# A change to a kernel

A Trainium2 kernel in Tile. Each change is traced through the code before it is run; then its result is given, and at the end why.

## The inputs

From the reference program:

~~~python
kernel_name = 'mk_cond_resid_d1_seqx_r2_855ae6'
def setup_inputs(seed: int=0):
    np.random.seed(seed)
    _w = jnp.asarray
    def _rec_inputs():
        import jax
        import jax.numpy as jnp
        _rk = jax.random.key(seed)
        x = -0.000125 + 0.9999 * jax.random.normal(jax.random.fold_in(_rk, 1), (8, 512, 1024), jnp.float32)
        _lenS = 512 - jax.random.randint(jax.random.fold_in(_rk, 7), (8,), 0, max(1, 512 // 4) + 1, jnp.int32)
        _lenS2 = 512 - jax.random.randint(jax.random.fold_in(_rk, 8), (8,), 0, max(1, 512 // 4) + 1, jnp.int32)
        cond_2048 = 7.82532e-05 + 0.0100527 * jax.random.normal(jax.random.fold_in(_rk, 11), (8, 1024), jnp.float32)
        return (x, cond_2048)
    x, cond_2048 = _rec_inputs()
    def _L0_cond_setup():
        import jax, jax.numpy as jnp
        import numpy as np
        NUM_BLOCKS = 8
        NUM_LAYERS = 4
        EPS = 1e-06
        key = jax.random.key(seed)
        ks = jax.random.split(key, 6)
        B, S, H = (4, 2048, 1024)
        inputs = jax.random.normal(ks[0], (B, S, H), dtype=jnp.float32)
        query_vectors = jax.random.normal(ks[1], (NUM_LAYERS, H), dtype=jnp.float32) * 0.01
        lim = float(np.sqrt(6.0 / (H + H)))
        Wk = jax.random.uniform(ks[2], (H, H), minval=-lim, maxval=lim, dtype=jnp.float32)
        Wo = jax.random.uniform(ks[3], (H, H), minval=-lim, maxval=lim, dtype=jnp.float32)
        rms_weight = jnp.ones((H,), dtype=jnp.float32)
        ln_gamma = jnp.ones((H,), dtype=jnp.float32)
        ln_beta = jnp.zeros((H,), dtype=jnp.float32)
        return {'inputs': inputs, 'layer_idx': 1, 'rms_weight': rms_weight, 'query_vectors': query_vectors, 'Wk': Wk, 'Wo': Wo, 'ln_gamma': ln_gamma, 'ln_beta': ln_beta}
    _L0_cond_all = _L0_cond_setup()
    _L0_cond_in = {k: v for k, v in _L0_cond_all.items() if k in ('rms_weight', 'Wk', 'Wo', 'ln_gamma', 'ln_beta')}
    del _L0_cond_all
    return {'x': x, 'cond_2048': cond_2048, 'L0_cond_rms_weight': _L0_cond_in['rms_weight'], 'L0_cond_Wk': _L0_cond_in['Wk'], 'L0_cond_Wo': _L0_cond_in['Wo'], 'L0_cond_ln_gamma': _L0_cond_in['ln_gamma'], 'L0_cond_ln_beta': _L0_cond_in['ln_beta']}
~~~

## The kernel

This version passes the check below. Parts that the changes do not touch are left out, as marked.

~~~python
from contextlib import ExitStack
import concourse.bass as bass
import concourse.tile as tile
from concourse import mybir
from concourse._compat import with_exitstack
F32 = mybir.dt.float32
BF16 = mybir.dt.bfloat16
AF = mybir.ActivationFunctionType
ALU = mybir.AluOpType
AX = mybir.AxisListType
P = 128
EPS = 1e-6
BIG = 1e30
LAYER = 1
NBLK = 8
GROUPS = (2, 2, 4)
SLOTS = {"x": 13, "A": 2, "big": 3, "s": 2, "lt": 2, "pr": 1, "tab": 2, "blkT": 1,
         "bss": 1, "sm": 1, "sk": 1, "sum": 8, }
LOADS = "w00 w01 x00 x01 x02 x03 w02 w03 w10 w11 w12 w13"
WARM = 12
FORMS = "eyy"
STATS = "D" * 16
SUMS = "GVPGPPVVGGGGVVPP"
FILL = (90.0, 0.7)
KINDS = "A" * 16 + "AAAD" * 4
UNITS = [[(2, "P")] * 2, [(2, "P")] * 2, [(2, "P")] * 4]
LAT = 0.15
EARLY = 0.3
ATT = (1000, 44, 60, 76)
PITCH = 2.45
class Buf:
    def __init__(self, fam, shape, dtype, name, turn=None):
        self.fam, self.shape, self.dtype, self.name, self.turn = fam, shape, dtype, name, turn
        self.users, self.slot, self.t = [], None, None
class Step:
    def __init__(self, name, eng, dur, fn, after, bufs, early, tail):
        self.name, self.eng, self.dur, self.fn = name, eng, dur, fn
        self.after, self.bufs, self.early, self.tail = list(after), list(bufs), early, tail
        self.next, self.due, self.start, self.end, self.fix, self.cap = [], 1e9, None, None, None, 1e9
class Plan:
    def __init__(self, slots):
        self.steps, self.slots = [], dict(slots)
    def add(self, name, eng, dur, fn, after=(), bufs=(), early=0.0, tail=0.0):
        s = Step(name, eng, dur, fn, [a for a in after if a is not None], bufs, early, tail)
        for a in s.after:
            a.next.append(s)
        for b in s.bufs:
            b.users.append(s)
        self.steps.append(s)
        return s
    def order(self):
# ... lines 52 to 58 left out
        left = {}
        ready = [s for s in self.steps if not waiting[s]]
        at = {s: 0.0 for s in ready}
        running, done, now = [], [], 0.0
# ... lines 63 to 66 left out
        def fits(s):
            need = {}
            for b in s.bufs:
                if b.slot is None:
                    need[b.fam] = need.get(b.fam, 0) + 1
                    if b.turn is not None and b.turn > min(turns[b.fam]):
                        return False
            return all(len(room[f]) >= n for f, n in need.items())
        while len(done) < len(self.steps):
# ... lines 76 to 82 left out
            while moved:
                moved = False
                for e in free:
# ... lines 86 to 102 left out
                    s.start, s.end = now, now + s.dur
                    free[e] = s.end
                    running.append(s)
                    done.append(s)
                    moved = True
                    for n in s.next:
                        waiting[n] -= 1
                        lag = 0.05 if n.eng == e and e != "SP" else LAT + s.tail
                        at[n] = max(at.get(n, 0.0), s.end + lag)
                        if not waiting[n]:
                            ready.append(n)
            later = [t for t in free.values() if t > now + 1e-9] + [at[s] for s in ready if at[s] > now + 1e-9]
# ... lines 115 to 132 left out
):
    nc = tc.nc
    B, S, H = x.shape
    HC = H // P
    QU = H // 4
    HF = QU // 2
    RT = 2
    VEC = 2
    assert sum(GROUPS) == B
    const = ctx.enter_context(tc.tile_pool(name="const", bufs=1))
    flow = ctx.enter_context(tc.tile_pool(name="flow", bufs=1))
    ps = ctx.enter_context(tc.tile_pool(name="ps", bufs=1, space=bass.MemoryType.PSUM))
    ctx.enter_context(tc.manual_schedule())
    plan = Plan(SLOTS)
    def flat(t):
        return t.rearrange("p a b -> p (a b)")
    def buf(fam, shape, name, dtype=F32, turn=None):
        return Buf(fam, shape, dtype, name, turn)
    def T(b):
        if b.t is None:
            pool = ps if b.fam in ("big", "s") else flow
            b.t = pool.tile(b.shape, b.dtype, tag=f"{b.fam}_{b.slot}", name=b.name)
        return b.t
    def fixed(shape, name, dtype=F32):
        return const.tile(shape, dtype, tag=name, name=name)
    xf = x.rearrange("b s h -> (b s) h")
    of = out.rearrange("b s h -> (b s) h")
    groups, at = [], 0
    for n, g in enumerate(GROUPS):
        lo, hi = at * S, (at + g) * S
# ... lines 163 to 169 left out
    GR, BR = 30, 31
    ident = fixed([P, P], "ident")
    diag4 = fixed([P, 32], "diag4")
    gbq = fixed([P, QU], "gbq")
    qw = fixed([P, QU], "qw")
    gam = fixed([P, H], "gam")
    junk = fixed([P, H], "junk", BF16)
    eps_t = fixed([P, 1], "eps_t")
    half_t = fixed([P, 4 * RT], "half_t")
    dots = [G for G in groups if FORMS[G["n"]] == "e"]
    gamq = {g == 4: fixed([P, QU], f"gamq{g}") for g in {G["g"] for G in dots}}
    own = {g: fixed([P, g], f"own{g}") for g in {G["g"] for G in dots}}
    for G in dots:
        G["xs"] = fixed([P, G["rows"], 4], f"xs{G['n']}")
        G["pst"] = fixed([P, 2], f"pst{G['n']}")
    bnt = fixed([P, 2, 6], "bnt")
    junkd = fixed([P, H], "junkd", BF16)
    pickgb = fixed([P, 2, P], "pickgb") if 4 in sizes else None
    b_v = Buf("A", [P, 4, QU], F32, "wq")
    b_w = Buf("A", [P, 6, P], F32, "wide")
    wq = lambda i: T(b_v)[:, i, :]
    blk = {g: fixed([P, 32], f"blk{g}") for g in sizes}
    direct = sorted({G["g"] for G in groups if not G["n"] or G in dots})
    spread = {g: fixed([P, 4, P], f"spread{g}") for g in direct}
    band = {g: fixed([P, P], f"band{g}") for g in sorted({G["g"] for G in groups[1:] if G not in dots})}
    pick = {g: fixed([P, 2, P], f"pick{g}") for g in sizes}
    far = {g: fixed([P, 32], f"far{g}") for g in sizes}
    stat = {
# ... lines 198 to 200 left out
    wkT = fixed([P, HC, H], "wkT")
    woT = fixed([P, HC, H], "woT")
    pool = nc.gpsimd
    def keep(v, pattern, base, mult, op=ALU.is_ge, fill=0.0):
        pool.affine_select(out=v, in_=v, pattern=pattern, compare_op=op, fill=fill, base=base, channel_multiplier=mult)
    def within(v, steps, base, width, fill=0.0):
        keep(v, steps, base, 1, fill=fill)
        keep(v, [[-s, n] for s, n in steps], width - 1 - base, -1, fill=fill)
    def spots(v, pattern, base, fill=1.0):
        keep(v, pattern, base, 1, ALU.not_equal, fill)
    def c_first():
        pool.memset(T(b_v), 0.0)
        pool.memset(gbq, 0.0)
        pool.memset(ident, 0.0)
        spots(ident, [[-1, P]], 0)
    def c_blk(g):
        pool.memset(blk[g], 1.0)
        within(blk[g], [[-16 // g, 32]], 0, 16 // g)
    def c_small():
        pool.memset(eps_t, EPS)
        pool.memset(half_t, -0.5)
        pool.memset(diag4, 0.0)
        for j in range(4):
            spots(diag4, [[-1, 32]], -32 * j)
        pool.memset(T(b_w), 0.0)
        for i, base in ((4, 0), (5, -GR)):
            spots(T(b_w)[:, i, :].rearrange("p (j m) -> p j m", j=4), [[-32, 4], [0, 32]], base)
        spots(T(b_w)[:, 0:4, :], [[-32, 4], [0, P]], -GR)
    def c_far(g):
        pool.memset(far[g], 0.0)
        for j in range(4):
            lo = far[g][32 * j : 32 * j + 32, : NBLK * g].rearrange("p (b n) -> p b n", n=NBLK)
            within(lo, [[-8, g], [0, NBLK]], 0, 8, fill=-BIG)
    def c_spread(g):
        pool.memset(spread[g], 1.0)
        within(spread[g].rearrange("p j (m i) -> p j m i", m=g), [[-32, 4], [-8, g], [0, P // g]], 0, 8)
    def c_band(g):
        pool.memset(band[g], 0.0)
        for h in range(2):
            lo = band[g][32 * h : 32 * h + 32].rearrange("p (m i) -> p m i", m=g)
            spots(lo, [[-1, g], [0, P // g]], -VEC)
    def c_pick(g):
        pool.memset(pick[g], 0.0)
        for k in range(2):
            v = pick[g][:, k, :].rearrange("p (r i m) -> p r i m", r=2, i=2)
            u = v[:, :, :, VEC : VEC + g]
            pool.memset(u, 1.0)
            within(u, [[0, 2], [-64, 2], [-8, g]], -32 * k, 8)
            if g == 4:
                pool.memset(pickgb[:, k, :], 0.0)
                v = pickgb[:, k, :].rearrange("p (r i m) -> p r i m", r=2, i=2)
            spots(v[:, :, :, 0:1], [[0, 2], [-64, 2], [0, 1]], -32 * k - GR, fill=-1.0 / H)
            spots(v[:, :, :, 1:2], [[0, 2], [-64, 2], [0, 1]], -32 * k - BR)
    def c_stat(form, g):
        if form == "e":
            pool.memset(own[g], 1.0)
            within(own[g], [[-(P // g), g]], 0, P // g)
        for t in stat[form, g]:
            pool.memset(t, 0.0)
            pool.memset(t[:, :, :, 1:2], 1.0)
            if form == "y":
                v = t[:, :, :, VEC : VEC + g]
                pool.memset(v, -1.0)
                within(v, [[0, RT], [0, 2], [-(P // g), g]], 0, P // g)
    first = plan.add("c_first", "POOL", 1.0, c_first, bufs=[b_v])
    c_b = {g: plan.add(f"c_blk{g}", "POOL", 0.5, lambda g=g: c_blk(g)) for g in sizes}
    small = plan.add("c_small", "POOL", 3.0, c_small, bufs=[b_w])
    c_f = {g: plan.add(f"c_far{g}", "POOL", 1.5, lambda g=g: c_far(g)) for g in sizes}
    c_p = {g: plan.add(f"c_pick{g}", "POOL", 1.5, lambda g=g: c_pick(g)) for g in sizes}
    c_sp = {g: plan.add(f"c_spread{g}", "POOL", 2.0, lambda g=g: c_spread(g)) for g in spread}
    c_bd = {g: plan.add(f"c_band{g}", "POOL", 0.6, lambda g=g: c_band(g)) for g in band}
    c_st = {k: plan.add(f"c_stat{k[0]}{k[1]}", "POOL", 1.2, lambda k=k: c_stat(*k)) for k in stat}
    def quarters(v):
        return v.rearrange("(j k) -> j k", j=4)
    def rows(t, k):
        return t.rearrange("(j m) c -> m j c", m=32)[k]
    def load_vectors():
        nc.scalar.dma_start(out=rows(wq(0), 0), in_=quarters(cond[LAYER]))
        nc.scalar.dma_start(out=rows(wq(1), 0), in_=quarters(rms_w))
        nc.scalar.dma_start(out=rows(gbq, GR), in_=quarters(gamma))
        nc.scalar.dma_start(out=rows(gbq, BR), in_=quarters(beta))
        nc.scalar.preload_act_table_set("natural_log_exp_and_others")
    vec = plan.add("vec", "ACT", 3.0, load_vectors, [first], [b_v], tail=2.0)
    rate = 2.45
    stage, xt = {}, {}
    loads = [(c[0], int(c[1]), int(c[2])) for c in LOADS.split()]
    loads += [("x", G["n"], t) for G in groups[1:] for t in range(G["rows"] // RT)]
    prev = None
    for kind, n, t in loads:
# ... lines 290 to 292 left out
        else:
            src = groups[n]["x_v"][t]
        prev = plan.add(
            f"ld_{kind}{n}_{t}", "SP", rate + (3.6 if prev is None else 0), lambda b=b, src=src: nc.sync.dma_start(out=T(b), in_=src),
            [], [b], tail=1.8,
        )
        prev.fix = len(xt) + len(stage) - 1000
# ... lines 300 to 303 left out
    qw_ok = plan.add("qw", "DVE", 0.4, lambda: nc.vector.tensor_copy(qw, T(b_q)), [s], [b_q])
    b_g = buf("big", [P, 4, QU], "pgam")
    def spread_gamma():
        for j in range(4):
            nc.tensor.matmul(T(b_g)[:, j, :], T(b_w)[:, j, :], gbq, start=True, stop=True)
    s = plan.add("pgam", "PE", 2.6, spread_gamma, [vec, small], [b_g, b_w])
    gam_ok = plan.add("gam", "ACT", 1.05, lambda: nc.scalar.copy(gam, flat(T(b_g))), [s], [b_g])
# ... lines 311 to 316 left out
        def gamq_ends():
            for j in range(4):
                keep(gamq[False][32 * j : 32 * j + 32, :], [[0, QU]], GR - 1, -1, fill=1.0)
        gamq_ok[False] = plan.add("gamq1", "POOL", 1.6, gamq_ends, [gamq_ok[False]])
    b_u = buf("big", [P, 4, P], "unread")
    def warm():
        for i in range(WARM):
            nc.tensor.matmul(T(b_u)[:, i % 4, :], ident, ident, start=True, stop=True)
# ... lines 325 to 327 left out
    def turn(which, s):
        sb, ld = stage[which, s]
        wT = (wkT, woT)[which].rearrange("p c (q f k) -> p c q f k", q=4, f=2)
        parts = []
        for h4 in range(2):
            pt = buf("big", [P, 4, RT * P], f"pt{which}_{s}_{h4}")
            def go(h4=h4, pt=pt):
                for c in range(4):
                    for r in range(RT):
                        nc.tensor.transpose(
                            T(pt)[:, c, r * P : (r + 1) * P], T(sb)[:, r, bass.ts(4 * h4 + c, P)], ident
                        )
            def evac(h4=h4, pt=pt):
                dst = wT[:, 4 * h4 : 4 * h4 + 4, 2 * (s % 2) : 2 * (s % 2) + 2, s // 2, :]
                src = T(pt).rearrange("p c (r k) -> p c r k", r=RT)
                (nc.scalar.copy if h4 == 0 else nc.vector.tensor_copy)(dst, src)
            a = plan.add(f"tr{which}_{s}_{h4}", "PE", 1.04, go, [ld, first], [sb, pt])
            parts.append(plan.add(
                f"ev{which}_{s}_{h4}", ("ACT", "DVE")[h4], (1.0, 1.2)[h4], evac, [a], [pt]
            ))
        turned[which, s] = parts
    for which in range(2):
        for s in range(4):
# ... lines 351 to 353 left out
    def attention(G):
        n, g, early = G["n"], G["g"], 2.0
        NB = NBLK * g
        def add(*a, **k):
            st = plan.add(*a, early=EARLY, **k)
            st.cap = ATT[n]
            return st
# ... lines 361 to 363 left out
        for t in range(nt):
# ... lines 365 to 368 left out
            if how != "P":
                src = buf("A", [P, H], f"two{n}_{t}")
                def both(xb=xb, src=src, e=pool if how == "G" else nc.vector):
                    e.tensor_tensor(T(src), T(xb)[:, 0, :], T(xb)[:, 1, :], ALU.add)
                ld = add(f"two{n}_{t}", "POOL" if how == "G" else "DVE", 2.37 if how == "G" else 1.15, both, [ld], [xb, src])
                parts = [lambda src=src: T(src)]
            def sums(t=t, parts=parts):
                for r, part in enumerate(parts):
                    for j in range(4):
                        nc.tensor.matmul(
                            T(bs)[32 * j : 32 * j + 32, :], blk[g], part()[:, bass.ts(j, QU)],
                            start=(t == 0 and r == 0), stop=(t == nt - 1 and r == len(parts) - 1),
                        )
            last = add(f"bs{n}_{t}", "PE", 0.525 * len(parts), sums, [ld, c_b[g], last], [bs, src])
        bss = buf("bss", [P, QU], f"bss{n}")
        a = add(f"bss{n}", "ACT", 0.4, lambda: nc.scalar.copy(T(bss), T(bs)), [last], [bs, bss])
        pblk = buf("s", [P, 2, P], f"pblk{n}")
        def to_columns():
            for c in range(2):
                nc.tensor.transpose(T(pblk)[:, c, :], T(bss)[:, bass.ts(c, P)], ident)
# ... lines 389 to 393 left out
        )
        def product(dst, wT, qs, lo, hi, cs=(0, HC)):
            for c in range(*cs):
                for j in qs:
                    nc.tensor.matmul(
                        dst[32 * j : 32 * j + 32, lo:hi], T(blkT)[:, c % 2, c // 2, :],
                        wT[:, c, j * QU + lo : j * QU + hi], start=(c == 0), stop=(c == HC - 1),
                    )
        keys = buf("s", [P, QU], f"keys{n}")
# ... lines 403 to 406 left out
        for i, (lo, hi, cs, need) in enumerate(parts):
# ... lines 408 to 412 left out
        sm = buf("sm", [P, 68], f"sm{n}")
        sk = buf("sk", [P, 2], f"sk{n}")
# ... lines 415 to 422 left out
        a2 = add(
            f"kq{n}", "DVE", 0.55,
            lambda: nc.vector.scalar_tensor_tensor(
                junkd[:, :QU], T(keys), 1.0, qw, ALU.mult, ALU.mult, accum_out=T(sk)[:, 0:1]
            ), [k, qw_ok], [keys, sk],
        )
        pc = buf("s", [P, 4, 32], f"pc{n}")
        row = lambda i: T(pc)[:, i, :NB]
        one = lambda i: T(pc)[:, 3, i : i + 1]
        def over_partitions():
            nc.tensor.matmul(row(0), ss().to_broadcast([P, P]), diag4[:, :NB], start=True, stop=True)
            nc.tensor.matmul(row(1), T(sk)[:, 0:1].to_broadcast([P, P]), diag4[:, :NB], start=True, stop=False)
            nc.tensor.matmul(row(1), ident, far[g][:, :NB], start=False, stop=True)
        pc_ok = add(f"pc{n}", "PE", 0.82, over_partitions, [a1, a2, small, c_f[g]], [pc, sm, sk])
        G["pc_ok"] = pc_ok
        def rms():
            nc.scalar.activation(lv(), row(0), AF.Ln, bias=eps_t, scale=1.0 / H)
            nc.scalar.activation(rk(), lv(), AF.Exp, scale=-0.5)
        a = add(f"rk{n}", "ACT", 0.5, rms, [pc_ok], [pc, sm])
        def scores():
            nc.vector.scalar_tensor_tensor(row(2), row(1), -1.0, rk(), ALU.mult, ALU.mult)
            nc.vector.tensor_reduce(T(sk)[:, 0:1], row(2), AX.X, ALU.min)
# ... lines 445 to 450 left out
        def weights():
            nc.vector.reciprocal(one(17), one(16))
            nc.vector.scalar_tensor_tensor(
                row(1), row(0), one(17), diag4[:, :NB], ALU.mult, ALU.mult, accum_out=wc()
            )
        w_ok = add(f"wt{n}", "DVE", 0.5, weights, [a], [pc, sk])
        V = buf("s", [P, QU], f"V{n}")
        pr = buf("pr", [P, QU], f"pr{n}")
        pb = buf("big", [P, 4, QU], f"pb{n}")
        ptab = buf("s", [P, 2, QU], f"ptab{n}")
        tab = buf("tab", [P, 2 * QU], f"tab{n}")
        G["pb"], G["tab"] = pb, tab
        def scaled(lo, hi):
            if g == 4:
                nc.vector.tensor_scalar(T(pr)[:, lo:hi], T(V)[:, lo:hi], wc(), None, ALU.mult)
            else:
                nc.vector.scalar_tensor_tensor(
                    T(pr)[:, lo:hi], T(V)[:, lo:hi], wc(), gbq[:, lo:hi], ALU.mult, ALU.add
                )
        def spread_out(lo, hi):
            for j in range(4):
                nc.tensor.matmul(T(pb)[:, j, lo:hi], spread[g][:, j, :], T(pr)[:, lo:hi], start=True, stop=True)
        def spread_tab():
            for h in range(2):
                r = slice(32 * h, 32 * h + 32)
                nc.tensor.matmul(flat(T(pb)[:, 2 * h : 2 * h + 2, :]), band[g][r, :], T(tab)[r, :], start=True, stop=True)
# ... lines 477 to 500 left out
        if G in dots:
            rows_of = buf("bss", [P, QU], f"prg{n}")
            c = add(
                f"prg{n}", "POOL", 0.65, lambda: pool.tensor_tensor(T(rows_of), T(pr), gamq[g == 4], ALU.mult),
                [c, gamq_ok[g == 4]], [rows_of, pr],
            )
        def table():
            for k in range(2):
                nc.tensor.matmul(T(ptab)[:, k, :], pick[g][:, k, :], T(rows_of), start=True, stop=g < 4)
                if g == 4:
                    nc.tensor.matmul(T(ptab)[:, k, :], pickgb[:, k, :], gbq, start=False, stop=True)
        a = add(f"ptab{n}", "PE", 1.05 if g < 4 else 2.0, table, [c, c_p[g]], [ptab, rows_of])
        G["tab_ok"] = add(f"tab{n}", "ACT", 0.6, lambda: nc.scalar.copy(T(tab), flat(T(ptab))), [a], [ptab, tab])
        if n and G not in dots:
            ends = [add(f"pb{n}", "PE", 1.12, spread_tab, [G["tab_ok"], c_bd[g]], [pb, tab])]
        G["pb_ok"] = ends
        if G in dots:
            pst = G["pst"]
            def spread_stats():
                for h in range(2):
                    nc.vector.bn_stats(out=bnt[:, h, :], in_=flat(T(pb)[:, 2 * h : 2 * h + 2, :]))
                nc.vector.bn_aggr(out=pst, in_=bnt)
                nc.vector.tensor_scalar(pst[:, 1:2], pst[:, 1:2], EPS, None, ALU.add)
            G["pst_ok"] = add(f"pst{n}", "DVE", 1.7, spread_stats, ends, [pb])
    used = {k: 0 for k in stat}
    last_use = {}
    def unit(G, tiles, how):
        n, g = G["n"], G["g"]
        add = plan.add
        NU = RT * len(tiles)
        k0 = G["first"] + RT * tiles[0]
        sums = buf("sum", [P, 4, NU], f"sum{k0}")
        at = lambda i: (xt[n, tiles[i // RT]][0], i % RT)
        X = lambda i: T(at(i)[0])[:, at(i)[1], :]
        sq, ys = [], []
        if G in dots:
            dotted(G, tiles, how, sums, X)
            return
        for i in range(NU):
            xb, ld = xt[n, tiles[i // RT]]
            y = add(
                f"y{k0 + i}", "DVE", 1.15,
                lambda i=i: nc.vector.scalar_tensor_tensor(
                    X(i), X(i), 1.0, flat(T(G["pb"])), ALU.mult, ALU.add, accum_out=T(sums)[:, 0, i : i + 1]
                ), [ld, *G["pb_ok"]], [xb, sums, G["pb"]],
            )
            ys.append(y)
            sq.append(add(
                f"sq{k0 + i}", "ACT", 1.27,
                lambda i=i: nc.scalar.activation(
                    junk, X(i), AF.Square, bias=T(sums)[:, 0, i : i + 1], scale=-float(H),
                    accum_out=T(sums)[:, 1, i : i + 1],
                ), [y], [xb, sums],
            ))
        def std():
            v = T(sums)
            if how == "P":
                pool.tensor_scalar(v[:, 2, :], v[:, 1, :], 1.0 / H**3, EPS, ALU.mult, ALU.add)
                pool.tensor_tensor(v[:, 3, :], v[:, 2, :], half_t[:, :NU], ALU.pow)
            else:
                nc.scalar.activation(v[:, 2, :], v[:, 1, :], AF.Ln, bias=eps_t, scale=1.0 / H**3)
                nc.scalar.activation(v[:, 3, :], v[:, 2, :], AF.Exp, scale=-0.5)
        if how == "P":
            rs = add(f"std{k0}", "POOL", 1.3 if NU > 2 else 1.0, std, [*sq, small], [sums])
        else:
            rs = add(f"std{k0}", "ACT", 0.45, std, [*sq, small], [sums])
        for t in tiles:
            pair(G, t, sums, RT * (t - tiles[0]), ys, rs)
    def dotted(G, tiles, how, sums, X):
        add = plan.add
        n, xs, pst = G["n"], G["xs"], G["pst"]
        NU = RT * len(tiles)
        i0 = RT * tiles[0]
        k0 = G["first"] + i0
        mean, var = xs[:, i0 : i0 + NU, 0], xs[:, i0 : i0 + NU, 1]
        dot = []
        for t in range(len(tiles)):
# ... lines 578 to 580 left out
                def moments(i):
                    for h in range(2):
                        nc.vector.bn_stats(out=bnt[:, h, :], in_=X(i)[:, bass.ts(h, 2 * QU)])
                    nc.vector.bn_aggr(out=xs[:, i0 + i, 0:2], in_=bnt)
# ... lines 585 to 599 left out
                def moments(i):
                    nc.scalar.mul(xs[:, i0 + i : i0 + i + RT, 0], xs[:, i0 + i : i0 + i + RT, 2], 1.0 / H)
                    nc.scalar.mul(xs[:, i0 + i : i0 + i + RT, 1], xs[:, i0 + i : i0 + i + RT, 3], 1.0 / H**3)
                ok = [add(f"xs{k0 + RT * t}", "ACT", 0.45, lambda t=t, f=moments: f(RT * t), ok)]
            for i in two:
                dot.append(add(
                    f"y{k0 + i}", "DVE", 1.15,
                    lambda i=i: nc.vector.scalar_tensor_tensor(
                        junkd, X(i), xs[:, i0 + i, 0:1], flat(T(G["pb"])), ALU.subtract, ALU.mult,
                        accum_out=T(sums)[:, 0, i : i + 1],
                    ), [*ok, *G["pb_ok"]], [xb, sums, G["pb"]],
                ))
        def gather():
            v = T(sums)
            pool.tensor_scalar(v[:, 1, :], v[:, 0, :], 2.0 / H, pst[:, 1:2], ALU.mult, ALU.add)
            pool.tensor_tensor(v[:, 1, :], v[:, 1, :], var, ALU.add)
            pool.tensor_scalar(v[:, 0, :], mean, pst[:, 0:1], float(H), ALU.add, ALU.mult)
        def std():
            v = T(sums)
            if how == "P":
                pool.tensor_tensor(v[:, 3, :], v[:, 1, :], half_t[:, :NU], ALU.pow)
            else:
                nc.scalar.activation(v[:, 2, :], v[:, 1, :], AF.Ln)
                nc.scalar.activation(v[:, 3, :], v[:, 2, :], AF.Exp, scale=-0.5)
        a = add(f"va{k0}", "POOL", 0.65, gather, [*dot, G["pst_ok"], small], [sums])
        if how == "P":
            rs = add(f"std{k0}", "POOL", 1.0, std, [a], [sums])
        else:
            rs = add(f"std{k0}", "ACT", 0.45, std, [a], [sums])
        for t in tiles:
            pair(G, t, sums, RT * (t - tiles[0]), None, rs)
    def pair(G, t, sums, o, ys, rs):
        n, g = G["n"], G["g"]
        xb, ld = xt[n, t]
        k0 = G["first"] + RT * t
        add = plan.add
        X = lambda r: T(xb)[:, r, :]
        sg = (FORMS[n], g)
        i = used[sg] % 2
        used[sg] += 1
        st = stat[sg][i]
        seen = (lambda r: ld) if G in dots else (lambda r: ys[o + r])
        def means():
            v = T(sums)[:, :, o : o + RT]
            pool.tensor_tensor(
                st[:, :, :, 0], v[:, 0, :].unsqueeze(2).to_broadcast([P, RT, 2]),
                v[:, 3, :].unsqueeze(2).to_broadcast([P, RT, 2]), ALU.mult,
            )
            if G in dots:
                for h in range(2):
                    pool.tensor_tensor(
                        st[:, :, h, VEC : VEC + g], v[:, 3, :].unsqueeze(2).to_broadcast([P, RT, g]),
                        own[g].unsqueeze(1).to_broadcast([P, RT, g]), ALU.mult,
                    )
        a = add(f"mu{k0}", "POOL", 0.65 if G in dots else 0.22, means, [rs, c_st[sg], last_use.get((sg, i))], [sums])
        pl = buf("s", [P, P], f"pl{k0}")
        a = add(
            f"pl{k0}", "PE", 0.35,
            lambda: nc.tensor.transpose(T(pl), st.rearrange("p r i k -> p (r i k)"), ident), [a], [pl],
        )
        last_use[sg, i] = a
        lt = buf("lt", [P, P], f"lt{k0}")
        lt_ok = add(f"lt{k0}", "ACT", 0.27, lambda: nc.scalar.copy(T(lt), T(pl)), [a], [pl, lt])
        C = [buf("big", [P, 2, 2 * QU], f"C{k0 + r}", turn=k0) for r in range(RT)]
        A = [buf("A", [P, H], f"A{k0 + r}", turn=k0 + r) for r in range(RT)]
        at_A = lambda r: T(A[r])
        if G in dots and "G" in KINDS[k0 : k0 + RT]:
            A = [buf("x", [P, RT, H], f"A{k0}")] * RT
            at_A = lambda r: T(A[r])[:, r, :]
        scale = lambda r: T(sums)[:, 3, o + r : o + r + 1]
        kinds = KINDS[k0 : k0 + RT]
        m, need, fin = [None] * RT, [lt_ok, G["tab_ok"]], []
        for r, kind in enumerate(kinds):
            if kind in "AP":
                a = add(
                    f"A{k0 + r}", "ACT", 1.05,
                    lambda r=r: nc.scalar.activation(at_A(r), gam, AF.Identity, bias=1.0, scale=scale(r)),
                    [rs, gam_ok], [A[r], sums],
                )
                m[r] = add(
                    f"m{k0 + r}", "POOL", 2.37,
                    lambda r=r: pool.tensor_tensor(X(r), X(r), at_A(r), ALU.mult), [a], [A[r], xb],
                )
            elif kind == "D":
                a = add(
                    f"A{k0 + r}", "ACT", 1.05,
                    lambda r=r: nc.scalar.activation(flat(T(C[r])), gam, AF.Identity, bias=1.0, scale=scale(r)),
                    [rs, gam_ok], [C[r], sums],
                )
                m[r] = add(
                    f"m{k0 + r}", "DVE", 1.15,
                    lambda r=r: nc.vector.tensor_tensor(X(r), X(r), flat(T(C[r])), ALU.mult), [a], [C[r], xb],
                )
                need.append(m[r])
            elif kind == "G":
                m[r] = add(
                    f"m{k0 + r}", "POOL", 2.37,
                    lambda r=r: pool.tensor_tensor(at_A(r), X(r), gam, ALU.mult), [seen(r), gam_ok], [A[r], xb],
                )
        def whole(r, start, stop):
            for h in range(2):
                nc.tensor.matmul(T(C[r])[:, h, :], ident, X(r)[:, bass.ts(h, 2 * QU)], start=start, stop=stop)
        for r, kind in enumerate(kinds):
            if kind == "G":
                need.append(add(
                    f"I{k0 + r}", "PE", 1.9, lambda r=r: whole(r, True, False), [seen(r), *G["pb_ok"]], [C[r], xb]
                ))
        def outer():
            for r, kind in enumerate(kinds):
                for h in range(2):
                    lo = 32 * (2 * r + h)
                    nc.tensor.matmul(
                        T(C[r])[:, h, :], T(lt)[lo : lo + 32, :], T(G["tab"])[lo : lo + 32, :],
                        start=kind != "G", stop=kind != "P",
                    )
        c = add(f"C{k0}", "PE", 1.14, outer, need, [*C, lt, G["tab"]])
        for r, kind in enumerate(kinds):
            if kind == "G":
                fin.append(add(
                    f"f{k0 + r}", "DVE", 1.15,
                    lambda r=r: nc.vector.scalar_tensor_tensor(
                        X(r), at_A(r), scale(r), flat(T(C[r])), ALU.mult, ALU.add
                    ), [c, m[r]], [C[r], A[r], xb, sums],
                ))
            elif kind == "P":
                a = add(f"I{k0 + r}", "PE", 1.9, lambda r=r: whole(r, False, True), [m[r], c], [C[r], xb])
                fin.append(add(
                    f"f{k0 + r}", "ACT", 1.05, lambda r=r: nc.scalar.copy(X(r), flat(T(C[r]))), [a], [C[r], xb]
                ))
            else:
                fin.append(add(
                    f"f{k0 + r}", "DVE", 1.15,
                    lambda r=r: nc.vector.tensor_tensor(X(r), X(r), flat(T(C[r])), ALU.add), [c, m[r]], [C[r], xb],
                ))
# ... lines 734 to 743 left out
    for G in groups:
        attention(G)
        at = 0
        for n, how in UNITS[G["n"]]:
# ... lines 748 to 750 left out
    done = plan.order()
# ... lines 752 to 764 left out
    block_attn_resid_kernel.plan = done
_INS = [
    "x", "cond_2048", "L0_cond_rms_weight", "L0_cond_Wk", "L0_cond_Wo", "L0_cond_ln_gamma", "L0_cond_ln_beta",
]
_OUTS = [((8, 512, 1024), "float32")]
def kernel(**inputs):
# ... lines 771 to 777 left out
    for name in _INS:
        a = _np.ascontiguousarray(inputs[name])
        arrays[f"in_{name}_dram"] = a
        args.append(nc.dram_tensor(f"in_{name}_dram", a.shape, _mybir.dt.from_np(a.dtype), kind="ExternalInput").ap())
    for i, (shape, dtype) in enumerate(_OUTS):
        dt = _mybir.dt.from_np(_np.dtype(dtype))
        args.append(nc.dram_tensor(f"out_{i}_dram", shape, dt, kind="ExternalOutput").ap())
# ... lines 785 to 790 left out
~~~

## The check

Each version is built for the chip and then run in the instruction-level simulator with its race detector on. The run must end, and the outputs must be finite and agree with the reference within bounds. A version can fail by a data race, a semaphore race, a deadlock, NaN or inf, wrong values, a read of memory that it has not written, or a refusal by the build. The simulator fills memory that was never written with NaN and refuses most reads of bytes that still belong to an earlier tile. Tile gives a tile its slot at its first write; tiles of one tag take their slots in the order in which the code first writes them, while other ready work may be reordered; a deadlock over slots is found when the kernel is built.

## Change 1, to the kernel above

~~~diff
--- before.py
+++ after.py
@@ -15,14 +15,16 @@
 NBLK = 8
 GROUPS = (2, 2, 4)
 SLOTS = {"x": 13, "A": 2, "big": 3, "s": 2, "lt": 2, "pr": 1, "tab": 2, "blkT": 1,
-         "bss": 1, "sm": 1, "sk": 1, "sum": 8, }
+         "bss": 1, "sm": 1, "sk": 1}
 LOADS = "w00 w01 x00 x01 x02 x03 w02 w03 w10 w11 w12 w13"
 WARM = 12
 FORMS = "eyy"
 STATS = "D" * 16
 SUMS = "GVPGPPVVGGGGVVPP"
+EVAC = "DAAD" * 4
+TURN = "AD" * 8
 FILL = (90.0, 0.7)
-KINDS = "A" * 16 + "AAAD" * 4
+KINDS = "GGADFRFR" + "ADGPFR" * 4
 UNITS = [[(2, "P")] * 2, [(2, "P")] * 2, [(2, "P")] * 4]
 LAT = 0.15
 EARLY = 0.3
@@ -100,6 +102,8 @@
                                 turns[b.fam].remove(b.turn)
                             left[b] = len(b.users)
                     ready.remove(s)
+                    if e == "SP" and not any(d.eng == e for d in done):
+                        s.dur += 3.6
                     s.start, s.end = now, now + s.dur
                     free[e] = s.end
                     running.append(s)
@@ -138,6 +142,7 @@
     HF = QU // 2
     RT = 2
     VEC = 2
+    RS = 7
     assert sum(GROUPS) == B
     const = ctx.enter_context(tc.tile_pool(name="const", bufs=1))
     flow = ctx.enter_context(tc.tile_pool(name="flow", bufs=1))
@@ -190,7 +195,7 @@
     wq = lambda i: T(b_v)[:, i, :]
     blk = {g: fixed([P, 32], f"blk{g}") for g in sizes}
     direct = sorted({G["g"] for G in groups if not G["n"] or G in dots})
-    spread = {g: fixed([P, 4, P], f"spread{g}") for g in direct}
+    spread = {g: fixed([P, P], f"spread{g}") for g in direct}
     band = {g: fixed([P, P], f"band{g}") for g in sorted({G["g"] for G in groups[1:] if G not in dots})}
     pick = {g: fixed([P, 2, P], f"pick{g}") for g in sizes}
     far = {g: fixed([P, 32], f"far{g}") for g in sizes}
@@ -198,6 +203,7 @@
         k: [fixed([P, RT, 2, 32], f"stat{k[0]}{k[1]}_{i}") for i in range(2)]
         for k in sorted({(FORMS[G["n"]], G["g"]) for G in groups})
     }
+    rise = fixed([P, 2 * QU], "rise")
     wkT = fixed([P, HC, H], "wkT")
     woT = fixed([P, HC, H], "woT")
     pool = nc.gpsimd
@@ -233,7 +239,9 @@
             within(lo, [[-8, g], [0, NBLK]], 0, 8, fill=-BIG)
     def c_spread(g):
         pool.memset(spread[g], 1.0)
-        within(spread[g].rearrange("p j (m i) -> p j m i", m=g), [[-32, 4], [-8, g], [0, P // g]], 0, 8)
+        for j in range(4):
+            lo = spread[g][32 * j : 32 * j + 32].rearrange("p (m i) -> p m i", m=g)
+            within(lo, [[-8, g], [0, P // g]], 0, 8)
     def c_band(g):
         pool.memset(band[g], 0.0)
         for h in range(2):
@@ -262,6 +270,10 @@
                 v = t[:, :, :, VEC : VEC + g]
                 pool.memset(v, -1.0)
                 within(v, [[0, RT], [0, 2], [-(P // g), g]], 0, P // g)
+    def c_rise():
+        pool.memset(rise, 0.0)
+        for j in range(4):
+            spots(rise[32 * j : 32 * j + 32, :], [[0, 2 * QU]], -1)
     first = plan.add("c_first", "POOL", 1.0, c_first, bufs=[b_v])
     c_b = {g: plan.add(f"c_blk{g}", "POOL", 0.5, lambda g=g: c_blk(g)) for g in sizes}
     small = plan.add("c_small", "POOL", 3.0, c_small, bufs=[b_w])
@@ -281,6 +293,12 @@
         nc.scalar.dma_start(out=rows(gbq, BR), in_=quarters(beta))
         nc.scalar.preload_act_table_set("natural_log_exp_and_others")
     vec = plan.add("vec", "ACT", 3.0, load_vectors, [first], [b_v], tail=2.0)
+    c_ri = plan.add("c_rise", "POOL", 3.2, c_rise)
+    def load_rise():
+        v = rise.rearrange("(r i m) c -> m r i c", r=RT, i=2)[RS]
+        for r in range(RT):
+            nc.scalar.dma_start(out=v[r], in_=gamma.rearrange("(i c) -> i c", i=2))
+    ri_ok = plan.add("rise", "ACT", 0.3, load_rise, [c_ri], tail=2.0)
     rate = 2.45
     stage, xt = {}, {}
     loads = [(c[0], int(c[1]), int(c[2])) for c in LOADS.split()]
@@ -293,7 +311,7 @@
         else:
             src = groups[n]["x_v"][t]
         prev = plan.add(
-            f"ld_{kind}{n}_{t}", "SP", rate + (3.6 if prev is None else 0), lambda b=b, src=src: nc.sync.dma_start(out=T(b), in_=src),
+            f"ld_{kind}{n}_{t}", "SP", rate, lambda b=b, src=src: nc.sync.dma_start(out=T(b), in_=src),
             [], [b], tail=1.8,
         )
         prev.fix = len(xt) + len(stage) - 1000
@@ -337,13 +355,14 @@
                         nc.tensor.transpose(
                             T(pt)[:, c, r * P : (r + 1) * P], T(sb)[:, r, bass.ts(4 * h4 + c, P)], ident
                         )
-            def evac(h4=h4, pt=pt):
+            how = EVAC[8 * which + 2 * s + h4]
+            def evac(h4=h4, pt=pt, how=how):
                 dst = wT[:, 4 * h4 : 4 * h4 + 4, 2 * (s % 2) : 2 * (s % 2) + 2, s // 2, :]
                 src = T(pt).rearrange("p c (r k) -> p c r k", r=RT)
-                (nc.scalar.copy if h4 == 0 else nc.vector.tensor_copy)(dst, src)
+                (nc.scalar.copy if how == "A" else nc.vector.tensor_copy)(dst, src)
             a = plan.add(f"tr{which}_{s}_{h4}", "PE", 1.04, go, [ld, first], [sb, pt])
             parts.append(plan.add(
-                f"ev{which}_{s}_{h4}", ("ACT", "DVE")[h4], (1.0, 1.2)[h4], evac, [a], [pt]
+                f"ev{which}_{s}_{h4}", {"A": "ACT", "D": "DVE"}[how], {"A": 1.0, "D": 1.2}[how], evac, [a], [pt]
             ))
         turned[which, s] = parts
     for which in range(2):
@@ -469,7 +488,8 @@
                 )
         def spread_out(lo, hi):
             for j in range(4):
-                nc.tensor.matmul(T(pb)[:, j, lo:hi], spread[g][:, j, :], T(pr)[:, lo:hi], start=True, stop=True)
+                r = slice(32 * j, 32 * j + 32)
+                nc.tensor.matmul(T(pb)[:, j, lo:hi], spread[g][r, :], T(pr)[r, lo:hi], start=True, stop=True)
         def spread_tab():
             for h in range(2):
                 r = slice(32 * h, 32 * h + 32)
@@ -529,31 +549,32 @@
         add = plan.add
         NU = RT * len(tiles)
         k0 = G["first"] + RT * tiles[0]
-        sums = buf("sum", [P, 4, NU], f"sum{k0}")
+        sums = fixed([P, 5, NU], f"sum{k0}")
+        one_ok = add(f"one{k0}", "POOL", 0.1, lambda: pool.memset(sums[:, 4, :], 1.0))
         at = lambda i: (xt[n, tiles[i // RT]][0], i % RT)
         X = lambda i: T(at(i)[0])[:, at(i)[1], :]
         sq, ys = [], []
         if G in dots:
-            dotted(G, tiles, how, sums, X)
+            dotted(G, tiles, how, sums, X, one_ok)
             return
         for i in range(NU):
             xb, ld = xt[n, tiles[i // RT]]
             y = add(
                 f"y{k0 + i}", "DVE", 1.15,
                 lambda i=i: nc.vector.scalar_tensor_tensor(
-                    X(i), X(i), 1.0, flat(T(G["pb"])), ALU.mult, ALU.add, accum_out=T(sums)[:, 0, i : i + 1]
-                ), [ld, *G["pb_ok"]], [xb, sums, G["pb"]],
+                    X(i), X(i), 1.0, flat(T(G["pb"])), ALU.mult, ALU.add, accum_out=sums[:, 0, i : i + 1]
+                ), [ld, *G["pb_ok"]], [xb, G["pb"]],
             )
             ys.append(y)
             sq.append(add(
                 f"sq{k0 + i}", "ACT", 1.27,
                 lambda i=i: nc.scalar.activation(
-                    junk, X(i), AF.Square, bias=T(sums)[:, 0, i : i + 1], scale=-float(H),
-                    accum_out=T(sums)[:, 1, i : i + 1],
-                ), [y], [xb, sums],
+                    junk, X(i), AF.Square, bias=sums[:, 0, i : i + 1], scale=-float(H),
+                    accum_out=sums[:, 1, i : i + 1],
+                ), [y], [xb],
             ))
         def std():
-            v = T(sums)
+            v = sums
             if how == "P":
                 pool.tensor_scalar(v[:, 2, :], v[:, 1, :], 1.0 / H**3, EPS, ALU.mult, ALU.add)
                 pool.tensor_tensor(v[:, 3, :], v[:, 2, :], half_t[:, :NU], ALU.pow)
@@ -561,12 +582,12 @@
                 nc.scalar.activation(v[:, 2, :], v[:, 1, :], AF.Ln, bias=eps_t, scale=1.0 / H**3)
                 nc.scalar.activation(v[:, 3, :], v[:, 2, :], AF.Exp, scale=-0.5)
         if how == "P":
-            rs = add(f"std{k0}", "POOL", 1.3 if NU > 2 else 1.0, std, [*sq, small], [sums])
+            rs = add(f"std{k0}", "POOL", 1.3 if NU > 2 else 1.0, std, [*sq, small], [])
         else:
-            rs = add(f"std{k0}", "ACT", 0.45, std, [*sq, small], [sums])
+            rs = add(f"std{k0}", "ACT", 0.45, std, [*sq, small], [])
         for t in tiles:
-            pair(G, t, sums, RT * (t - tiles[0]), ys, rs)
-    def dotted(G, tiles, how, sums, X):
+            pair(G, t, sums, RT * (t - tiles[0]), ys, rs, one_ok)
+    def dotted(G, tiles, how, sums, X, one_ok):
         add = plan.add
         n, xs, pst = G["n"], G["xs"], G["pst"]
         NU = RT * len(tiles)
@@ -606,29 +627,29 @@
                     f"y{k0 + i}", "DVE", 1.15,
                     lambda i=i: nc.vector.scalar_tensor_tensor(
                         junkd, X(i), xs[:, i0 + i, 0:1], flat(T(G["pb"])), ALU.subtract, ALU.mult,
-                        accum_out=T(sums)[:, 0, i : i + 1],
-                    ), [*ok, *G["pb_ok"]], [xb, sums, G["pb"]],
+                        accum_out=sums[:, 0, i : i + 1],
+                    ), [*ok, *G["pb_ok"]], [xb, G["pb"]],
                 ))
         def gather():
-            v = T(sums)
+            v = sums
             pool.tensor_scalar(v[:, 1, :], v[:, 0, :], 2.0 / H, pst[:, 1:2], ALU.mult, ALU.add)
             pool.tensor_tensor(v[:, 1, :], v[:, 1, :], var, ALU.add)
             pool.tensor_scalar(v[:, 0, :], mean, pst[:, 0:1], float(H), ALU.add, ALU.mult)
         def std():
-            v = T(sums)
+            v = sums
             if how == "P":
                 pool.tensor_tensor(v[:, 3, :], v[:, 1, :], half_t[:, :NU], ALU.pow)
             else:
                 nc.scalar.activation(v[:, 2, :], v[:, 1, :], AF.Ln)
                 nc.scalar.activation(v[:, 3, :], v[:, 2, :], AF.Exp, scale=-0.5)
-        a = add(f"va{k0}", "POOL", 0.65, gather, [*dot, G["pst_ok"], small], [sums])
+        a = add(f"va{k0}", "POOL", 0.65, gather, [*dot, G["pst_ok"], small], [])
         if how == "P":
-            rs = add(f"std{k0}", "POOL", 1.0, std, [a], [sums])
+            rs = add(f"std{k0}", "POOL", 1.0, std, [a], [])
         else:
-            rs = add(f"std{k0}", "ACT", 0.45, std, [a], [sums])
+            rs = add(f"std{k0}", "ACT", 0.45, std, [a], [])
         for t in tiles:
-            pair(G, t, sums, RT * (t - tiles[0]), None, rs)
-    def pair(G, t, sums, o, ys, rs):
+            pair(G, t, sums, RT * (t - tiles[0]), None, rs, one_ok)
+    def pair(G, t, sums, o, ys, rs, one_ok):
         n, g = G["n"], G["g"]
         xb, ld = xt[n, t]
         k0 = G["first"] + RT * t
@@ -640,10 +661,11 @@
         st = stat[sg][i]
         seen = (lambda r: ld) if G in dots else (lambda r: ys[o + r])
         def means():
-            v = T(sums)[:, :, o : o + RT]
+            v = sums[:, :, o : o + RT]
             pool.tensor_tensor(
-                st[:, :, :, 0], v[:, 0, :].unsqueeze(2).to_broadcast([P, RT, 2]),
-                v[:, 3, :].unsqueeze(2).to_broadcast([P, RT, 2]), ALU.mult,
+                st[:, :, :, 0 : RS + 1 : RS],
+                v[:, 0:5:4, :].rearrange("p f r -> p r f").unsqueeze(2).to_broadcast([P, RT, 2, 2]),
+                v[:, 3, :].unsqueeze(2).unsqueeze(3).to_broadcast([P, RT, 2, 2]), ALU.mult,
             )
             if G in dots:
                 for h in range(2):
@@ -651,7 +673,7 @@
                         st[:, :, h, VEC : VEC + g], v[:, 3, :].unsqueeze(2).to_broadcast([P, RT, g]),
                         own[g].unsqueeze(1).to_broadcast([P, RT, g]), ALU.mult,
                     )
-        a = add(f"mu{k0}", "POOL", 0.65 if G in dots else 0.22, means, [rs, c_st[sg], last_use.get((sg, i))], [sums])
+        a = add(f"mu{k0}", "POOL", 0.65 if G in dots else 0.25, means, [rs, one_ok, c_st[sg], last_use.get((sg, i))], [])
         pl = buf("s", [P, P], f"pl{k0}")
         a = add(
             f"pl{k0}", "PE", 0.35,
@@ -659,78 +681,15 @@
         )
         last_use[sg, i] = a
         lt = buf("lt", [P, P], f"lt{k0}")
-        lt_ok = add(f"lt{k0}", "ACT", 0.27, lambda: nc.scalar.copy(T(lt), T(pl)), [a], [pl, lt])
-        C = [buf("big", [P, 2, 2 * QU], f"C{k0 + r}", turn=k0) for r in range(RT)]
+        if TURN[k0 // RT] == "A":
+            lt_ok = add(f"lt{k0}", "ACT", 0.27, lambda: nc.scalar.copy(T(lt), T(pl)), [a], [pl, lt])
+        else:
+            lt_ok = add(f"lt{k0}", "DVE", 0.25, lambda: nc.vector.tensor_copy(T(lt), T(pl)), [a], [pl, lt])
+        kinds = KINDS[k0 : k0 + RT]
+        C = [buf("big", [P, 2, 2 * QU], f"C{k0 + r}", turn=k0 + r) for r in range(RT)]
         A = [buf("A", [P, H], f"A{k0 + r}", turn=k0 + r) for r in range(RT)]
-        at_A = lambda r: T(A[r])
-        if G in dots and "G" in KINDS[k0 : k0 + RT]:
-            A = [buf("x", [P, RT, H], f"A{k0}")] * RT
-            at_A = lambda r: T(A[r])[:, r, :]
-        scale = lambda r: T(sums)[:, 3, o + r : o + r + 1]
-        kinds = KINDS[k0 : k0 + RT]
-        m, need, fin = [None] * RT, [lt_ok, G["tab_ok"]], []
-        for r, kind in enumerate(kinds):
-            if kind in "AP":
-                a = add(
-                    f"A{k0 + r}", "ACT", 1.05,
-                    lambda r=r: nc.scalar.activation(at_A(r), gam, AF.Identity, bias=1.0, scale=scale(r)),
-                    [rs, gam_ok], [A[r], sums],
-                )
-                m[r] = add(
-                    f"m{k0 + r}", "POOL", 2.37,
-                    lambda r=r: pool.tensor_tensor(X(r), X(r), at_A(r), ALU.mult), [a], [A[r], xb],
-                )
-            elif kind == "D":
-                a = add(
-                    f"A{k0 + r}", "ACT", 1.05,
-                    lambda r=r: nc.scalar.activation(flat(T(C[r])), gam, AF.Identity, bias=1.0, scale=scale(r)),
-                    [rs, gam_ok], [C[r], sums],
-                )
-                m[r] = add(
-                    f"m{k0 + r}", "DVE", 1.15,
-                    lambda r=r: nc.vector.tensor_tensor(X(r), X(r), flat(T(C[r])), ALU.mult), [a], [C[r], xb],
-                )
-                need.append(m[r])
-            elif kind == "G":
-                m[r] = add(
-                    f"m{k0 + r}", "POOL", 2.37,
-                    lambda r=r: pool.tensor_tensor(at_A(r), X(r), gam, ALU.mult), [seen(r), gam_ok], [A[r], xb],
-                )
-        def whole(r, start, stop):
-            for h in range(2):
-                nc.tensor.matmul(T(C[r])[:, h, :], ident, X(r)[:, bass.ts(h, 2 * QU)], start=start, stop=stop)
-        for r, kind in enumerate(kinds):
-            if kind == "G":
-                need.append(add(
-                    f"I{k0 + r}", "PE", 1.9, lambda r=r: whole(r, True, False), [seen(r), *G["pb_ok"]], [C[r], xb]
-                ))
-        def outer():
-            for r, kind in enumerate(kinds):
-                for h in range(2):
-                    lo = 32 * (2 * r + h)
-                    nc.tensor.matmul(
-                        T(C[r])[:, h, :], T(lt)[lo : lo + 32, :], T(G["tab"])[lo : lo + 32, :],
-                        start=kind != "G", stop=kind != "P",
-                    )
-        c = add(f"C{k0}", "PE", 1.14, outer, need, [*C, lt, G["tab"]])
-        for r, kind in enumerate(kinds):
-            if kind == "G":
-                fin.append(add(
-                    f"f{k0 + r}", "DVE", 1.15,
-                    lambda r=r: nc.vector.scalar_tensor_tensor(
-                        X(r), at_A(r), scale(r), flat(T(C[r])), ALU.mult, ALU.add
-                    ), [c, m[r]], [C[r], A[r], xb, sums],
-                ))
-            elif kind == "P":
-                a = add(f"I{k0 + r}", "PE", 1.9, lambda r=r: whole(r, False, True), [m[r], c], [C[r], xb])
-                fin.append(add(
-                    f"f{k0 + r}", "ACT", 1.05, lambda r=r: nc.scalar.copy(X(r), flat(T(C[r]))), [a], [C[r], xb]
-                ))
-            else:
-                fin.append(add(
-                    f"f{k0 + r}", "DVE", 1.15,
-                    lambda r=r: nc.vector.tensor_tensor(X(r), X(r), flat(T(C[r])), ALU.add), [c, m[r]], [C[r], xb],
-                ))
+        two = buf("x", [P, RT, H], f"AA{k0}")
+        fin = [row(G, t, r, kinds[r], X, xb, sums[:, 3, o + r : o + r + 1], rs, lt, lt_ok, seen(r), C[r], A[r], two) for r in range(RT)]
         if k0 + RT == S * B // P:
             for r in range(RT):
                 add(
@@ -741,6 +700,50 @@
         add(
             f"st{k0}", "SP", rate, lambda: nc.sync.dma_start(out=G["out_v"][t], in_=T(xb)), fin, [xb], tail=1.8,
         ).due = 60.0 + PITCH * (k0 + 2)
+    def row(G, t, r, kind, X, xb, scale, rs, lt, lt_ok, seen, C, A, two):
+        n = G["n"]
+        k = G["first"] + RT * t + r
+        add = plan.add
+        at_A = lambda: T(A)
+        if kind == "G" and G in dots:
+            A = two
+            at_A = lambda: T(two)[:, r, :]
+        need = [lt_ok, G["tab_ok"]]
+        blocks = [slice(32 * (2 * r + h), 32 * (2 * r + h) + 32) for h in range(2)]
+        def factor(out):
+            nc.scalar.activation(out, gam, AF.Identity, bias=1.0, scale=scale)
+        def outer(rhs, start=True, stop=True):
+            for h in range(2):
+                nc.tensor.matmul(T(C)[:, h, :], T(lt)[blocks[h], :], rhs[blocks[h], :], start=start, stop=stop)
+        def whole(start, stop):
+            for h in range(2):
+                nc.tensor.matmul(T(C)[:, h, :], ident, X(r)[:, bass.ts(h, 2 * QU)], start=start, stop=stop)
+        if kind in "AP":
+            a = add(f"A{k}", "ACT", 1.05, lambda: factor(at_A()), [rs, gam_ok], [A])
+            m = add(f"m{k}", "POOL", 2.37, lambda: pool.tensor_tensor(X(r), X(r), at_A(), ALU.mult), [a], [A, xb])
+        elif kind == "G":
+            m = add(f"m{k}", "POOL", 2.37, lambda: pool.tensor_tensor(at_A(), X(r), gam, ALU.mult), [seen, gam_ok], [A, xb])
+            need.append(add(f"I{k}", "PE", 1.9, lambda: whole(True, False), [seen, *G["pb_ok"]], [C, xb]))
+        else:
+            if kind == "D":
+                a = add(f"A{k}", "ACT", 1.05, lambda: factor(flat(T(C))), [rs, gam_ok], [C])
+            else:
+                a = add(f"A{k}", "PE", 0.57, lambda: outer(rise), [lt_ok, ri_ok], [C, lt])
+            m = add(f"m{k}", "DVE", 1.15, lambda: nc.vector.tensor_tensor(X(r), X(r), flat(T(C)), ALU.mult), [a], [C, xb])
+            need.append(m)
+        c = add(f"C{k}", "PE", 0.57, lambda: outer(T(G["tab"]), kind != "G", kind not in "PR"), need, [C, lt, G["tab"]])
+        if kind in "PR":
+            a = add(f"I{k}", "PE", 1.9, lambda: whole(False, True), [m, c], [C, xb])
+            return add(f"f{k}", "ACT", 1.05, lambda: nc.scalar.copy(X(r), flat(T(C))), [a], [C, xb])
+        if kind == "G":
+            return add(
+                f"f{k}", "DVE", 1.15,
+                lambda: nc.vector.scalar_tensor_tensor(X(r), at_A(), scale, flat(T(C)), ALU.mult, ALU.add),
+                [c, m], [C, A, xb],
+            )
+        return add(
+            f"f{k}", "DVE", 1.15, lambda: nc.vector.tensor_tensor(X(r), X(r), flat(T(C)), ALU.add), [c, m], [C, xb]
+        )
     for G in groups:
         attention(G)
         at = 0
~~~

### Trace

1. The diff, hunk by hunk.
 - Constants: the `sum` family goes; `EVAC`, `TURN` and a new `KINDS` arrive.
 - `order`: the 3.6 for the first load moves there. `RS = 7`.
 - `spread` shrinks from `[P, 4, P]` to `[P, P]`, and `c_spread` is rebuilt per 32-row block.
 - `rise` `[P, 512]` is new: `c_rise`, then a DMA of gamma into four rows.
 - Weight evacuation picks its engine from `EVAC`.
 - `spread_out` uses row slices `32*j..32*j+32` of `spread` and `pr`, into PSUM `pb`.
 - `sums` becomes a const tile `[P, 5, NU]`, with plane 4 set to 1.
 - `means` writes `st` columns 0 and 7.
 - `lt` may be copied by DVE. `C` gets one turn per row. The row work moves to `row()`, with new kinds F and R.

2. String lengths. `KINDS` is 8 + 6*4 = 32, and the rows are 8*512/128 = 32. `TURN` has 16 letters and `k0 // RT` ends at 15. `EVAC` has 16 and `8*which + 2*s + h4` ends at 8+6+1 = 15. All indices are in range.

3. Is SBUF full? Growth is 2048 (`rise`) + 8*96 (`sums`, padded) - 8*64 - 1536 (`spread` for g = 2) = 768 bytes. Printed total: weights 65536; x 106496; A 8192; gam, junk, junkd 8192; ident, diag4, gbq, qw 2688; eps, half 64; gamq, own, xs, pst, bnt 1280; pickgb 1024; blk, far 512; spread 512; band 1024; pick 2048; stat 3072; rise 2048; sums 768; lt, pr, tab, blkT, bss 8192; sm, sk 320. That is 211968 against 212992 (208 KiB, approximate in the Trainium skill). It fits by about 1024 bytes, unless an unprinted tile exists.

4. Who writes `rise`? `c_rise` zeroes all of it; `spots(..., -1)` tests p - 1 per 32-row block, so row 1 becomes 1.0. `load_rise` fills partitions 64r + 32i + 7 with `gamma` half i, after `c_ri`. The destination steps 32 partitions in dim 0 only. The F matmul depends on `ri_ok`. Every byte has a writer.

5. Does `means` form legal patterns? `0 : RS + 1 : RS` gives columns 0 and 7. `v[:, 0:5:4, :]` gives planes 0 and 4; rearranged and broadcast it is [P, 2, 2, 2], as is plane 3. Three free dims fit the three-dim form. Plane 4 is written by `one{k0}`, and `mu` lists `one_ok`. Plane 0 holds the sum, plane 3 the rstd, so column 7 gets rstd. All operands are SBUF, as GpSimd requires.

6. Does column 7 disturb the table product? `pick` is zeroed, and for g = 4 `pickgb` too; columns 0 and 1 (for g = 4 in `pickgb`) and 2..2+g-1 are set, at most 5. So row 7 of `tab` in each block is zero, and rstd times it adds nothing. In `outer(rise)` row 1 meets `st` column 1 (1.0) and row 7 meets rstd: C = 1 + gamma*rstd, the same factor as `AF.Identity, bias=1.0`.

7. Row kinds. F: `A` on PE, `m` reads C, then `C{k}` with start=True; `need` contains `m`, so the overwrite follows the read. R: `C{k}` with stop=False, then `whole(False, True)` after [m, c] adds the updated X into the same banks, then the ACT copy. G: `whole(True, False)` precedes `outer(start=False)` through `need`; `f` combines `at_A*scale + C`. P follows R's pattern with POOL. Each h uses 512 fp32, one bank of its own.

8. Slots. `big` has 3 and each row holds one. For row 0 and 1, kind G in the dotted group, `two` takes an x slot. The loads before group 1 number 12, plus `AA0` makes 13, and weight stages free as they are turned, so attention 0 can finish. Its `m` needs only its load and `gam_ok`, long before x is exhausted. `order` is partly left out, so nothing firmer follows; no cycle is shown.

9. Unconverted `T(sums)`? `dotted` is partly left out; the printed uses are all converted, with `sums` dropped from every buffer list shown.

10. Now `spread_out`. The old line used `spread[g][:, j, :]` with `T(pr)[:, lo:hi]`: K = 128, the whole array each time. The new lines:
 `r = slice(32 * j, 32 * j + 32)`
 `nc.tensor.matmul(T(pb)[:, j, lo:hi], spread[g][r, :], T(pr)[r, lo:hi], ...)`.
 Values first: block j of `spread` keeps p' - 8m in [0, 8), and the old zero rows outside the block are simply dropped. The product is the same.

11. Where do these land? `pb` is `[P, 4, QU]` with QU = 256 fp32, 1024 bytes per j. j = 0 covers bytes 0..1023 and j = 1 covers 1024..2047 of the first bank; j = 2 and 3 share the second. j = 0 runs in row tile 0, j = 1 in row tile 32, j = 2 in 64, j = 3 in 96. All write 128 output partitions, so all four quadrants.

12. Is anything ordering j = 0 against j = 1? They are consecutive TensorE instructions of one step, with no wait between. The Trainium skill's TensorE page says matmuls in different row groups run concurrently, starting about 4 ns apart. The PSUM page says different row tiles must not access one bank at the same time, software must keep them apart, and such writes raised `PSUM_COLLISION`. Tile gives two TensorE instructions queue order only, which does not cover different row tiles. Disjoint columns do not help. The pairs (0, 1) and (2, 3) collide.

13. Do the neighbours avoid this? `spread_tab` also slices rows 32h, yet writes `2*h : 2*h + 2`, a whole bank per h. `outer` gives each h its own bank. `product` and `sums` split by output partitions, that is by column tile. Only the changed `spread_out` puts two row tiles into one bank.

14. Is it reached? `direct` holds g = 2 from group 0, and `c_spread` is built for it. The calling lines are left out, but group 0's `pb` has no other printed writer, and `spread_tab` is added only under `if n and G not in dots`.

15. Forecast. The strongest fault is the pair of row-tiled writes into one `pb` bank in group 0, present on every schedule because the two matmuls are adjacent. Slot starvation and space remain only possible. The new arithmetic holds. The likely result is a PSUM bank conflict reported as a race; the residual doubt is whether the simulator models overlap between row tiles.

Verdict before the run: it fails with a data race (chance of passing: 27 in 100).

### Result

The version failed with a data race.

~~~text
PsumBankConflict: PSUM bank conflict (core 0): PE WRITE(pb0_748) and the earlier PE WRITE(pb0_748) both use PSUM bank 0, partitions 0-31, and nothing orders them: the earlier instruction is PE instruction #288 and engine PE is only synchronized with PE instructions through #267. PSUM collision: two Tensor Engine matmuls from different row tiles (stationary operands at SBUF partitions 0 and 32, tiling mode 32x128) write the same PSUM bank quadrant (partitions 0-127 and 0-127) without ordering. The PE array runs different row tiles of one tiling mode concurrently; on trn2 this is NRT error 1004 (PSUM_COLLISION) at 4 or more fp32 columns per matmul and silently wrong sums at 1-2 columns.
Prior Instruction I-749 :  PE Matmult wait:S[DVE_49]>=43 out=[dt.float32@pb0_748_set:[[1024, 128], [1, 128]]] in=[dt.float32@pr0_728_set:[[256, 32], [1, 128]], dt.float32@spread2_83_set:[[128, 32], [1, 128]]] start_tensor_calc=True stop_tensor_calc=True tile_size=(32, 128) tile_position=(0, 0) 
Current Instruction I-750 :  PE Matmult out=[dt.float32@pb0_748_set+256:[[1024, 128], [1, 128]]] in=[dt.float32@pr0_728_set+8192:[[256, 32], [1, 128]], dt.float32@spread2_83_set+4096:[[128, 32], [1, 128]]] start_tensor_calc=True stop_tensor_calc=True tile_size=(32, 128) tile_position=(32, 0) 
~~~

## Trying a fix

Step 12 found it: I-749 and I-750 are `spread_out`'s j = 0 and j = 1, row tiles 0 and 32, both writing bank 0 of `pb0`. The 128-column writes show halves, so j = 1 may also need ordering before the next half's j = 0.

~~~diff
--- before.py
+++ after.py
@@ -488,7 +488,12 @@
                 )
         def spread_out(lo, hi):
-            for j in range(4):
-                r = slice(32 * j, 32 * j + 32)
-                nc.tensor.matmul(T(pb)[:, j, lo:hi], spread[g][r, :], T(pr)[r, lo:hi], start=True, stop=True)
+            v = T(pb)
+            for k in range(2):
+                if lo or k:
+                    c = lo - 1 + k
+                    nc.vector.tensor_copy(v[:, k:4:2, lo : lo + 1], v[:, 1 - k : 4 : 2, c : c + 1])
+                for j in (k, k + 2):
+                    r = slice(32 * j, 32 * j + 32)
+                    nc.tensor.matmul(v[:, j, lo:hi], spread[g][r, :], T(pr)[r, lo:hi], start=True, stop=True)
         def spread_tab():
             for h in range(2):
~~~

Each DVE copy reads columns that the earlier two matmuls wrote and writes columns that the next two overwrite, so PE waits through DVE at every change of row tile within a bank. The two matmuls between copies use separate banks. No space is added. The second half's copy assumes that the left-out callers go upward in adjacent halves, which the message makes likely. Faults in the new row kinds may still be hidden. Chance of passing: 77 in 100.

The patched version passed the check.

The run found no conflict left, either between the two passes of a half or before the next half. The patch cures the fault in the simulator, though it was not run on a chip. It gives up the overlap of row tiles sharing a bank and puts DVE copies inside a PE step that `plan` does not count. That the left-out callers go upward in adjacent halves was a guess. A full-height `spread` would also remove the row tiles, but its 1536 bytes more exceed by 512 the 1024 bytes that step 3 finds left under its approximate limit, so other space might have to be freed.

## Why change 1 failed

The deciding rule is in the Trainium skill's PSUM page: matmuls in different row tiles may not write one bank and quadrant at the same time, and software must order them. Before the change, `spread[g][:, j, :]` contracted over all 128 rows with zeros outside block j, so `spread_out` used no separate row tiles. A chip would be harmed: that page measured error 1004 at 4 or more fp32 columns.

The trace in hindsight. The forecast before the first run was right. Step 12 decided it, from the layout in step 11 and the row slices in step 10. The message stops at the pair (0, 1); the pair (2, 3) was not reached there, and the patch orders both.

The space sum of 211968 bytes, the growth of 768 and the string lengths recount correctly. Step 12 names the pairs inside one call.

Step 8 rested on the partly left-out `order`, step 9 on `dotted`, and step 14 on unseen calls of `spread_out`. The build and simulation of the failing version settle the doubts about space and build-time slots, and its report shows that the simulator models row tiles. The patched version leaves `row()`, `rise` and the fixed `sums` as the change wrote them, so its pass covers them too.

To carry over. When a full-height matmul is cut into 32-row slices of its operands, list the bank and output quadrants of each slice, across successive calls as well: two slices in different row tiles must not write one bank and quadrant unless more than queue order keeps them apart, even where their columns are disjoint.
